# A change to a kernel

A Trainium2 kernel in raw Bass. Each change is traced through the code before it is run; then its result is given, and at the end why.

## The inputs

From the reference program:

~~~python
kernel_name = 'mk_sandwich_d2_jaxref_r4_0d4db4'
~~~

The reference program's inputs, by name, type and shape:

~~~text
L0_attn_x: float32 [2, 2048, 256]
L0_attn_rms1_w: float32 [256]
L0_attn_rms2_w: float32 [256]
L0_attn_W_in: float32 [1024, 256]
L0_attn_conv_w: float32 [512, 1, 4]
L0_attn_conv_b: float32 [512]
L0_attn_W_xproj: float32 [96, 512]
L0_attn_W_dt: float32 [512, 64]
L0_attn_b_dt: float32 [512]
L0_attn_A_log: float32 [512, 16]
L0_attn_D_skip: float32 [512]
L0_attn_W_out: float32 [256, 512]
L0_attn_W_router: float32 [8, 256]
L0_attn_gate_w: float32 [8, 512, 256]
L0_attn_up_w: float32 [8, 512, 256]
L0_attn_down_w: float32 [8, 256, 512]
L0_ffn_W_r: float32 [256, 256]
L0_ffn_W_k: float32 [256, 256]
L0_ffn_W_v: float32 [256, 256]
L0_ffn_mu_r: float32 [256]
L0_ffn_mu_k: float32 [256]
L1_attn_w_qkv: float32 [768, 256]
L1_attn_b_qkv: float32 [768]
L1_attn_w_o: float32 [256, 256]
L1_attn_b_o: float32 [256]
L1_ffn_ln1_weight: float32 [256]
L1_ffn_ln1_bias: float32 [256]
L1_ffn_ln2_weight: float32 [256]
L1_ffn_ln2_bias: float32 [256]
L1_ffn_qkv_weight: float32 [384, 256]
L1_ffn_proj_weight: float32 [256, 256]
L1_ffn_router_weight: float32 [8, 256]
L1_ffn_moe_w1: float32 [8, 256, 512]
L1_ffn_moe_w2: float32 [8, 512, 256]
~~~

## The kernel

This version passes the check below. Parts that the changes do not touch are left out, as marked.

~~~python
import concourse.bass as bass
from concourse import mybir
from contextlib import ExitStack
fp32 = mybir.dt.float32
bf16 = mybir.dt.bfloat16
i32 = mybir.dt.int32
u32 = mybir.dt.uint32
ALU = mybir.AluOpType
ACT = mybir.ActivationFunctionType
AX = mybir.AxisListType
P = 128
D = 256
DC = D // P
B, L = 2, 2048
TILES = B * L // P
BT = L // P
ED = 512
EC = ED // P
NS = 16
R = 64
KC = 4
T = 512
TJ = T // P
NB = L // T
E = 8
# ... lines 26 to 32 stand in the diff
    a, b, i = unit
    return per * b + off if i is None else i * (per * a) + (per * b + off)
class Link:
    def __init__(self, eng, sem, base=0, pad=None):
        self.eng, self.sem, self.n, self.base, self.pad = eng, sem, 0, base, pad
    def __call__(self, ins, padded=False):
        self.n += 1
        ins.then_inc(self.sem, 1)
        self.eng.wait_ge(self.sem, self.base + self.n)
# ... lines 42 to 49 left out
    def sb(self, name, shape, dt=fp32):
        return self.ctx.enter_context(self.nc.sbuf_tensor(f"{self.tag}_{name}", shape, dt))
    def ps(self, name, shape, dt=fp32):
        return self.ctx.enter_context(self.nc.psum_tensor(f"{self.tag}_{name}", shape, dt))
    def sem(self, name):
        s = self.nc.alloc_semaphore(name=f"{self.tag}_{name}")
        self.sems.append(s)
        return s
# ... lines 58 to 61 left out
class Persistent:
    def __init__(self, nc, ctx):
        m = Mem(nc, ctx, "k", None)
        self.sems = []
        self.ident = m.sb("ident", [P, P])
        self.H = m.sb("hidden", [P, TILES, D])
        self.LG = m.sb("logits", [P, TILES, E])
        self.MU = m.sb("row_mean", [P, TILES])
        self.R2 = m.sb("row_scale", [P, TILES])
# ... lines 71 to 75 left out
        self.zero2 = m.sb("zero2", [P, DC])
# ... lines 77 to 84 stand in the diff
        block = ctx.enter_context(nc.Block())
        @block.gpsimd
        def _(pool):
            pool.memset(per.ident[:], 0.0).then_inc(s, 1)
            pool.wait_ge(s, 1)
            pool.affine_select(out=per.ident[:], in_=per.ident[:], compare_op=ALU.not_equal, fill=1.0,
                               base=0, pattern=[[-1, P]], channel_multiplier=1).then_inc(s, 1)
            pool.memset(per.MU[:], 0.0).then_inc(s, 1)
            pool.memset(per.zero2[:], 0.0).then_inc(s, 1)
            pool.wait_ge(s, 4)
def mamba_phase(nc, io, per):
    H, LG, R2, ident = per.H, per.LG, per.R2, per.ident
    NBUF = 4
    with ExitStack() as ctx:
# ... lines 99 to 126 left out
        hn = shared[:].rearrange("p (a d) -> p a d", d=D)
# ... lines 128 to 137 left out
        hs = [m.sb(f"hs{k}", [P, EC, T]) for k in range(NBUF)]
        carry = m.sb("carry", [P, 2, EC, NS])
        acc = [m.sb(f"acc{s}", [P, TJ, ED]) for s in range(2)]
        part = m.sb("part", [P, TJ // 2, ED])
        w_m = hs[0][:, 0:DC, :]
        taps = hs[1]
        dA = [m.ps(f"dA{c}", [P, T]) for c in range(EC)]
# ... lines 145 to 147 left out
        s_w = m.sem("weights")
# ... lines 149 to 156 stand in the diff
        s_pv = m.sem("variance")
# ... lines 158 to 161 left out
        s_rr = m.sem("rms")
        s_hn = m.sem("hn")
        s_xn = m.sem("layer_norm")
        s_halo = m.sem("halo")
        s_full = {"X": m.sem("x_task_full"), "Y": m.sem("y_task_full")}
        s_free = {"X": m.sem("x_task_free"), "Y": m.sem("y_task_free")}
# ... lines 168 to 227 left out
        def added_count(U, n, j):
# ... lines 229 to 235 stand in the diff
            return (2, hf, i)
# ... lines 237 to 240 left out
        block = ctx.enter_context(nc.Block())
        @block.sync
        def _(sp):
            xv = io["L0_attn_x"].rearrange("b (j p) d -> p (b j) d", p=P)
            sp.dma_start(xl[:], xv[:, 0:TJ, :]).then_inc(s_x, 16)
            sp.dma_start(w_m, io["w_in"][:, :, 0:ED]).then_inc(s_wm, 16)
            sp.dma_start(taps[:], io["conv_w"]).then_inc(s_wm, 16)
            for t, n in ((rms1, "rms1"), (conv_b, "conv_b"), (w_proj, "w_proj0"), (w_dt, "w_dt"), (b_dt, "b_dt"),
# ... lines 249 to 258 stand in the diff
            def load_b(n, s):
                sp.dma_start(b_bc[:, n % NBUF, :], io["b_rows"][s, n:n + 1, :].broadcast_to([P, T])).then_inc(s_bl[n % NBUF], 16)
# ... lines 261 to 266 left out
            with sp.Fori(0, NB) as i:
                for hf in range(2):
                    U = unit(i, hf)
                    F = after(U)
                    for n in range(NS):
                        if n == 1:
                            t0 = i * TJ + (BT if hf == 0 else TJ)
                            sp.wait_ge(s_xn, lin(U, 1, 1))
                            sp.dma_start(xl[:], xv[:, bass.ds(t0, TJ), :]).then_inc(s_x, 16)
# ... lines 276 to 281 stand in the diff
                            sp.wait_ge(s_bst, lin(F, 32, 32))
# ... lines 283 to 289 stand in the diff
            pool.memset(eps_rms[:], EPS_RMS).then_inc(s_const, 1)
            pool.memset(z[1][:], 0.0).then_inc(s_prep, 1)
            pool.memset(acc[1][:], 0.0).then_inc(s_prep, 1)
            pool.memset(xc[1][:], 0.0).then_inc(s_prep, 1)
            pool.memset(H[:, BT - TJ:BT, :], 0.0).then_inc(s_prep, 1)
            pool.sem_inc(s_add, NO)
# ... lines 296 to 336 left out
            with pool.Fori(0, NB) as i:
                for hf in range(2):
                    U = unit(i, hf)
                    F = after(U)
                    tile0 = i * TJ + (BT - TJ if hf == 0 else 0)
                    for n in range(NS):
                        if n == 2:
# ... lines 344 to 351 stand in the diff
                        for q in range(2):
                            product(U, n + 1, q, hf if n + 1 < NS else 1 - hf)
                            add(U, n, 2 * q + 1, hf if n else 1 - hf)
                        if n == 12:
                            rms(tile0, lambda per_: lin(U, per_, per_))
# ... lines 357 to 366 left out
        def _(act):
# ... lines 368 to 384 left out
            def evac(name, U, F, s, silu=False):
# ... lines 386 to 405 left out
                elif name == "dt":
                    if U is not None:
                        act.wait_ge(s_bst, lin(U, 32, 32))
                    act.activation(dbc[:], ps[0:R + 2 * NS, :], ACT.Copy).then_inc(done, 1)
# ... lines 410 to 412 left out
                elif name == "ct":
                    act.activation(c_tok[s][:], ps[:, 0:TJ * ROWS].rearrange("p (a n) -> p a n", n=ROWS)[:, :, R + NS:],
                                   ACT.Copy).then_inc(done, 1)
                elif name in ("g0", "g1"):
                    act.activation(h2T_of(s)[:, k, :], ps[:], ACT.Copy, scale=per.rms2[:, k:k + 1]).then_inc(done, 1)
            def copy_x1(tile0):
# ... lines 419 to 424 stand in the diff
                act.activation(z[1 - s][:], z[1 - s][:], ACT.Silu).then_inc(s_zc, 1)
                for c in range(EC - 1):
# ... lines 427 to 430 left out
            def softplus_exp(F, s):
                act.wait_ge(s_sp, lin(F, EC + 1, EC))
                act.activation(u[s][:], u[s][:], ACT.Exp, scale=-1.0).then_inc(s_sp, 1)
            def softplus_round(F, s):
                act.wait_ge(s_sp, lin(F, EC + 1, EC + 1))
# ... lines 436 to 484 left out
            with act.Fori(0, NB) as i:
                for hf in range(2):
                    U = unit(i, hf)
                    F = after(U)
                    tile0 = i * TJ + (BT - TJ if hf == 0 else 0)
# ... lines 490 to 502 left out
                    for n in range(NS):
# ... lines 504 to 509 left out
                        act.activation(carry[:, here, :, (n - 1) % NS], hs[(n - 1) % NBUF][:, :, T - 1],
                                       ACT.Copy).then_inc(s_carry, 1)
                        if n == 0:
                            layer_norms(U, i * TJ + BT * hf)
                        for name in MID_ACT.get(n, []):
                            task(name)
                        factor(U, n + 1, 1, there)
# ... lines 517 to 527 stand in the diff
            end = (0, 2 * NB, None)
# ... lines 529 to 542 stand in the diff
                for j in range(TJ):
# ... lines 544 to 569 left out
                dve.tensor_tensor(z[s][:, c, :], (fx if b == "X" else fy)[:], z[s][:, c, :], ALU.mult).then_inc(s_free[b], 1)
# ... lines 571 to 618 left out
            with dve.Fori(0, NB) as i:
                link = Link(dve, s_d, i * PER_D + pre, pad)
                for hf in range(2):
                    U = unit(i, hf)
                    F = after(U)
                    tile0 = i * TJ + (BT - TJ if hf == 0 else 0)
# ... lines 625 to 646 left out
                            residual(1, fx, tile0).then_inc(s_free["X"], 1)
# ... lines 648 to 689 left out
        def _(pe):
# ... lines 691 to 793 left out
            pe.wait_ge(s_da, 2 * NB * NS * EC + EC)
            for c in range(EC):
                output(dA[c], c, 1).then_inc(s_yl, 1)
            pe.wait_ge(s_yg, EC)
            y_end = len(FSEQ["Y"]) + 2 * NB * len(SEQ["Y"])
            for q, name in enumerate(("o0", "o1", "g0", "g1", "r")):
                pe.wait_ge(s_free["Y"], y_end + q)
                if name == "g0":
# ... lines 802 to 811 stand in the diff
        prob = m.sb("prob", [P, TILES, E])
        rsum = m.sb("rsum", [P, TILES])
        v8 = m.sb("v8", [P, TILES, 8])
        i8 = m.sb("i8", [P, TILES, 8], u32)
# ... lines 816 to 819 left out
        before = m.sb("before", [P, P], bf16)
# ... lines 821 to 825 left out
        cnt_i = m.sb("cnt_i", [P, E], i32)
        tiles_f = m.sb("tiles_f", [P, E])
# ... lines 828 to 848 stand in the diff
        def _(sp):
            n = load_weights(sp, s_wl)
# ... lines 851 to 878 stand in the diff
            def wide(a):
                return a.unsqueeze(2).broadcast_to([P, TILES, E])
            link(dve.tensor_reduce(out=mx[:], in_=LG[:], axis=AX.X, op=ALU.max))
            dve.tensor_tensor(prob[:], LG[:], wide(mx[:]), ALU.subtract).then_inc(s_mx, 1)
            dve.wait_ge(s_e, 1)
            link(dve.tensor_reduce(out=rsum[:], in_=prob[:], axis=AX.X, op=ALU.add))
            link(dve.reciprocal(rsum[:], rsum[:]))
            link(dve.tensor_tensor(prob[:], prob[:], wide(rsum[:]), ALU.mult))
# ... lines 887 to 890 left out
                last = dve.max_index(i8[:, j, :], v8[:, j, :], prob[:, j, :])
# ... lines 892 to 898 stand in the diff
            link(ins)
# ... lines 900 to 902 left out
            for e in range(E):
                last = dve.tensor_tensor_scan(upto[:, e, :], onesf[:], tot[:, :, e], 0.0, ALU.mult, ALU.add)
# ... lines 905 to 909 left out
            link(dve.tensor_tensor_scan(cum[:], onesf[:, 0:E], tiles_f[:], 0.0, ALU.mult, ALU.add))
            link(dve.tensor_tensor(base[:], cum[:], tiles_f[:], ALU.subtract))
            link(dve.tensor_scalar(base[:], base[:], float(P), None, ALU.mult))
            link(dve.tensor_tensor(pos[:], upto[:].rearrange("p e a -> p a e"), tot, ALU.subtract))
            link(dve.tensor_tensor(pos[:], pos[:], rank_ps[:].rearrange("p (a e) -> p a e", e=E), ALU.add))
# ... lines 915 to 945 stand in the diff
        hT = [m.sb(f"hT{k}", [P, FC, P]) for k in range(2)]
        ys = [m.sb(f"ys{k}", [P, D]) for k in range(2)]
        x_ps = m.ps("x", [P, DC, P])
        u_ps = [m.ps(f"u{k}", [P, FF]) for k in range(2)]
# ... lines 950 to 956 stand in the diff
        s_up = m.sem("up")
# ... lines 958 to 962 left out
        s_ys = m.sem("y_copied")
        block = ctx.enter_context(nc.Block())
        def at(s, off=0, per_=1):
# ... lines 966 to 971 stand in the diff
            fours, rest = divmod(NSTEP - first - last_steps, 4)
            assert rest == 0
            with eng.Fori(0, fours) as i:
                for q in range(4):
# ... lines 976 to 996 stand in the diff
        def _(act):
            def head(s, k, n):
                act.wait_ge(s_up, at(s, 1))
                if n is None or n >= 2:
                    act.wait_ge(s_h if w_gate is not None else s_hp, at(s, -1))
# ... lines 1002 to 1005 left out
            def tail(s, k, n):
                act.wait_ge(s_hp, at(s, 1))
# ... lines 1008 to 1010 left out
            def body(s, k, n):
                head(s, k, n)
                if n != 0:
                    tail((s[0], s[1] - 1, s[2]), 1 - k, None if n is None else n - 1)
# ... lines 1015 to 1017 left out
        def _(dve):
            def x_in(s, k, n):
# ... lines 1020 to 1031 left out
            def body(s, k, n):
                x_in(s, k, n)
                if n != 0:
                    p, kp, np_ = (s[0], s[1] - 1, s[2]), 1 - k, None if n is None else n - 1
                    if w_gate is not None:
                        dve.wait_ge(s_gs, at(p, 1))
                        if np_ is None or np_ >= 2:
                            dve.wait_ge(s_hp, at(p, -1))
                        dve.tensor_tensor(h[kp][:], gs[kp][:], u_ps[kp][:], ALU.mult).then_inc(s_h, 1)
                    if n is None or n >= 3:
                        y_out((s[0], s[1] - 3, s[2]), 1 - k, None if n is None else n - 3)
            steps(dve, 8, body, 3)
            if w_gate is not None:
                p, kp = (0, NSTEP - 1, None), (NSTEP - 1) % 2
                dve.wait_ge(s_gs, NSTEP)
                dve.wait_ge(s_hp, NSTEP - 2)
                dve.tensor_tensor(h[kp][:], gs[kp][:], u_ps[kp][:], ALU.mult).then_inc(s_h, 1)
            for s in range(NSTEP - 3, NSTEP):
                y_out((0, s, None), s % 2, s)
# ... lines 1051 to 1061 stand in the diff
                pe.wait_ge(s_xT, at(s, 1))
                if n is None or n >= 2:
                    pe.wait_ge(s_h, at(s, -1))
# ... lines 1065 to 1086 left out
            def body(s, k, n):
                if n != NSTEP - 1:
                    x_in((s[0], s[1] + 1, s[2]), 1 - k, None if n is None else n + 1)
                up(s, k, n)
                if n != 0:
                    turn((s[0], s[1] - 1, s[2]), 1 - k, None if n is None else n - 1)
                    if n != 1:
                        down((s[0], s[1] - 2, s[2]), k, None if n is None else n - 2)
# ... lines 1095 to 1098 left out
class Residual:
    def __init__(self, m, per, x, again=True, twice=False):
        self.per, self.x, self.again, self.twice = per, x, again, twice
# ... lines 1102 to 1116 left out
        self.s_sc = m.sem("r_scaled")
# ... lines 1118 to 1124 left out
        link(last, padded=True)
# ... lines 1126 to 1138 left out
    def scale(self, act, U, s):
        act.wait_ge(self.s_rs, lin(U, 1, 1))
        for j in range(TJ):
            last = act.activation(self.r[s][:, j, :], self.r[s][:, j, :], ACT.Identity,
                                  scale=self.rs[s][:, j:j + 1], bias=self.nb[s][:, j:j + 1])
        last.then_inc(self.s_sc, 1)
    def add(self, dve, link, U, s, t0, old=None):
# ... lines 1146 to 1155 left out
        link(last, padded=True)
        for j in range(TJ):
            last = dve.bn_aggr(self.agg2[:, j, :], self.st2[:, j, :])
        link(last, padded=True)
        dve.tensor_copy(self.per.MV[:, bass.ds(t0, TJ), :], self.agg2[:])
        last = dve.tensor_scalar(self.v2[s][:, 0, :], self.agg2[:, :, 1], EPS_LN, None, ALU.add)
        if self.twice:
            last = dve.tensor_scalar(self.v2[s][:, 1, :], self.agg2[:, :, 1], 1.0 + EPS_LN, EPS_LN * EPS_LN, ALU.mult, ALU.add)
        last.then_inc(self.s_v2, 1)
    def final(self, pool, U, s, t0):
        pool.wait_ge(self.s_v2, lin(U, 1, 1))
        pool.tensor_tensor(self.per.RS[:, bass.ds(t0, TJ)], self.v2[s][:, 0, :], self.half[:], ALU.pow)
# ... lines 1168 to 1182 stand in the diff
        s_d = m.sem("chain")
# ... lines 1184 to 1213 stand in the diff
            if store is None:
                res.final(pool, (0, NU - 1, None), (NU - 1) % 2, (NU - 1) * TJ)
        @block.scalar
        def _(act):
            for u in range(NU):
                res.scale(act, (0, u, None), u % 2)
        @block.vector
        def _(dve):
            link = Link(dve, s_d, 0, pad)
            def add(u):
                if x_in is not None:
# ... lines 1225 to 1238 stand in the diff
                    add(u - 1)
            add(NU - 1)
def pipelined(body, head, tail, eng, after_loop=None):
# ... lines 1242 to 1255 left out
def tile0_of(U):
    a, b, i = U
    t = (b % 2) * BT + (b // 2) * TJ
    return t if i is None else i * TJ + t
def normalised(dve, out, per, x, t0, width=D):
    for j in range(TJ):
        last = dve.tensor_scalar(out[:, j, 0:width], x[:, t0 + j, :], per.MV[:, t0 + j, 0:1], per.RS[:, bass.ds(t0 + j, 1)],
                                 ALU.subtract, ALU.mult)
    return last
def channel_mix_phase(nc, io, per, x):
    with ExitStack() as ctx:
        m = Mem(nc, ctx, "c", per.sems)
        res = Residual(m, per, x)
# ... lines 1269 to 1291 left out
        s_r = m.sem("r")
# ... lines 1293 to 1297 left out
        block = ctx.enter_context(nc.Block())
        @block.sync
        def _(sp):
            for t, n in ((w_r, "w_r"), (w_k, "w_k"), (w_v, "w_v"), (mu, "mu")):
                sp.dma_start(t[:], io[n]).then_inc(s_w, 16)
            sp.wait_ge(s_w, 64)
# ... lines 1304 to 1309 left out
            def body(U, s, n):
                if n is None or n >= 2:
                    res.scale(act, shifted(U, -2), s)
                act.wait_ge(s_k, lin(U, 1, 1))
                act.activation(ka[s][:], k_ps[:], ACT.Relu).then_inc(s_relu, 1)
                act.wait_ge(s_relu, lin(U, 1, 1))
                act.activation(ka[s][:], ka[s][:], ACT.Square).then_inc(s_ka, 1)
                if n != 2 * NB - 1:
                    copy_aT(shifted(U, 1), 1 - s)
                act.wait_ge(s_r, lin(U, 1, 1))
                act.activation(sig[s][:], r_ps[:], ACT.Sigmoid).then_inc(s_sig, 1)
# ... lines 1321 to 1325 left out
        def _(pool):
            res.constants(pool)
            def body(U, s, n):
                res.inverse(pool, U, s)
                if n != 0:
                    res.final(pool, shifted(U, -1), 1 - s, tile0_of(shifted(U, -1)))
            last = (0, 2 * NB - 1, None)
            pipelined(body, lambda: None, lambda: res.final(pool, last, 1, tile0_of(last)), pool)
# ... lines 1334 to 1418 left out
def attention_matrix_phase(nc, io, per, x):
    with ExitStack() as ctx:
# ... lines 1421 to 1434 left out
        rows = [m.sb(f"rows{b}", [1, 2, D]) for b in range(B)]
# ... lines 1436 to 1441 left out
        s_c = m.sem("const")
        s_a = m.sem("a")
        s_g = m.sem("gram")
# ... lines 1445 to 1448 left out
        block = ctx.enter_context(nc.Block())
        @block.sync
        def _(sp):
            for t, n in ((w_kT, "att_w_kT"), (w_vT, "att_w_vT"), (w_q, "att_w_q"), (w_oT, "att_w_oT"),
                         (b_rows, "att_b_rows"), (b_q, "att_b_q")):
                sp.dma_start(t[:], io[n]).then_inc(s_w, 16)
            sp.wait_ge(s_w, N_W)
        @block.gpsimd
        def _(pool):
            pool.iota(head_i[:], pattern=[[1, D]], base=0, channel_multiplier=0).then_inc(s_c, 1)
            pool.iota(row_i[:], pattern=[[0, D]], base=0, channel_multiplier=1).then_inc(s_c, 1)
            pool.memset(zero[:], 0.0).then_inc(s_c, 1)
            for s in range(2):
                pool.memset(a[s][:, :, D:], 1.0).then_inc(s_c, 1)
        @block.vector
        def _(dve):
# ... lines 1465 to 1473 left out
            for b in range(B):
                with dve.Fori(0, NB // 2) as i:
                    for k in range(2):
                        dve.wait_ge(s_g, i * 2 + (b * NB + k + 1))
                        t0 = i * (2 * TJ) + (b * BT + k * TJ)
# ... lines 1479 to 1553 left out
        res = Residual(m, per, x, twice=True)
# ... lines 1555 to 1560 left out
        s_c = m.sem("ones")
# ... lines 1562 to 1567 left out
        block = ctx.enter_context(nc.Block())
        @block.gpsimd
        def _(pool):
            pool.memset(ones[:], 1.0).then_inc(s_c, 1)
            res.constants(pool)
            def body(U, s, n):
                res.inverse(pool, U, s)
                if n != 0:
                    res.final(pool, shifted(U, -1), 1 - s, tile0_of(shifted(U, -1)))
            last = (0, 2 * NB - 1, None)
            pipelined(body, lambda: None, lambda: res.final(pool, last, 1, tile0_of(last)), pool)
# ... lines 1579 to 1585 left out
            def body(U, s, n):
                if n != 2 * NB - 1:
                    copy_aT(shifted(U, 1), 1 - s)
                act.wait_ge(s_o, lin(U, 1, 1))
                if n is None or n >= 2:
                    act.wait_ge(res.s_x, lin(U, 1, -1))
                act.activation(res.r[s][:], o_ps[s][:], ACT.Copy).then_inc(s_cp, 1)
                if n != 0:
                    res.scale(act, shifted(U, -1), 1 - s)
# ... lines 1595 to 1650 left out
def pair_attention_phase(nc, io, per, x):
    N = 2 * NB
    Q = 2
    with ExitStack() as ctx:
# ... lines 1655 to 1664 left out
        part = m.sb("part", [P, 2, Q, D])
# ... lines 1666 to 1681 left out
        s_n = m.sem("normed")
# ... lines 1683 to 1693 left out
        block = ctx.enter_context(nc.Block())
# ... lines 1695 to 1697 left out
        def _(sp):
            for t, n in ((w_qkv, "w_qkv"), (w_proj, "w_proj"), (ln_w, "ln1_w"), (ln_b, "ln1_b")):
                sp.dma_start(t[:], io[n]).then_inc(s_w, 16)
            sp.wait_ge(s_w, 64)
# ... lines 1702 to 1729 left out
        def _(dve):
            link = [Link(dve, s_d, 0, pad)]
            def norm(U, s):
                t0 = tiles(U)
# ... lines 1734 to 1767 left out
            def hidden(U, s):
                t0 = tiles(U)
# ... lines 1770 to 1850 left out
def router_phase(nc, io, per):
    with ExitStack() as ctx:
        m = Mem(nc, ctx, "r", per.sems)
        w = m.sb("w", [P, DC, E])
        n2 = [m.sb(f"n{s}", [P, TJ, D]) for s in range(2)]
# ... lines 1856 to 1864 left out
        s_n = m.sem("normed")
        s_t = m.sem("transposed")
# ... lines 1867 to 1878 stand in the diff
            pool.wait_ge(s_half, 1)
            pool.wait_ge(s_v, 2)
            def body(U, s, n):
                t = bass.ds(tile0_of(U), TJ)
                pool.tensor_tensor(per.R2[:, t], v[:, t], half[:], ALU.pow).then_inc(s_pw, 1)
            pipelined(body, lambda: None, lambda: None, pool)
        @block.vector
        def _(dve):
            def norm(U, s):
                t0 = tile0_of(U)
# ... lines 1889 to 1894 stand in the diff
                last.then_inc(s_n, 1)
            def body(U, s, n):
                if n is None or n + 2 < 2 * NB:
                    norm(shifted(U, 2), s)
                dve.wait_ge(s_l, lin(U, 1, 1))
                dve.tensor_copy(per.LG[:, bass.ds(tile0_of(U), TJ), :], l_ps[s][:]).then_inc(s_lc, 1)
            def head():
                dve.tensor_scalar(v[:], per.MV2[:, :, 1], EPS_LN, None, ALU.add).then_inc(s_v, 1)
                dve.tensor_copy(per.MU[:], per.MV2[:, :, 0]).then_inc(s_v, 1)
# ... lines 1904 to 1908 left out
        def _(act):
            act.wait_ge(s_w, 48)
            def body(U, s, n):
                act.wait_ge(s_t, lin(U, 1, 1))
                if n is None or n >= 2:
                    act.wait_ge(s_l, lin(U, 1, -1))
                for c in range(DC):
                    last = act.activation(nT[s][:, c, :], t_ps[:, c, :], ACT.Identity, scale=per.ln2_w[:, c:c + 1],
                                          bias=per.ln2_b[:, c:c + 1])
                last.then_inc(s_nT, 1)
            pipelined(body, lambda: None, lambda: None, act)
# ... lines 1920 to 1930 left out
            def body(U, s, n):
                if n != 2 * NB - 1:
                    turn(shifted(U, 1), 1 - s)
                pe.wait_ge(s_nT, lin(U, 1, 1))
                if n is None or n >= 2:
                    pe.wait_ge(s_lc, lin(U, 1, -1))
                for j in range(TJ):
                    for c in range(DC):
                        last = pe.matmul(l_ps[s][:, j, :], nT[s][:, c, j * P:(j + 1) * P], w[:, c, :], start=c == 0, stop=c == DC - 1)
                last.then_inc(s_l, 1)
# ... lines 1941 to 1982 left out
def moe_block(nc, io, per, tag, names, ff_gated, scale, shift):
    with ExitStack() as ctx:
# ... lines 1985 to 1988 left out
        def load(sp, sem):
            pairs = [(w_up, names[0])] + ([(w_gate, names[2])] if ff_gated else []) + [(w_down, names[1])]
            for t, n in pairs:
                sp.dma_start(t[:], io[n]).then_inc(sem, 16)
            return 16 * len(pairs)
        routing_phase(nc, io, per, tag + "r", load)
        moe_phase(nc, io, per, tag + "e", w_up, w_gate, w_down, scale, shift)
def program(nc, io):
    with ExitStack() as ctx:
        per = Persistent(nc, ctx)
# ... lines 1999 to 2003 left out
        X = late.sb("residual", [P, TILES, D])
        per.AM = late.sb("attention_matrix", [P, B, DC, D])
        per.AR = late.sb("attention_row", [1, B, D])
        xv = io["L0_attn_x"].rearrange("b (j p) d -> p (b j) d", p=P)
# ... lines 2008 to 2017 left out
def kernel(**inputs):
# ... lines 2019 to 2023 left out
# ... lines 2024 to 2031 stand in the diff
~~~

## The check

Each version is built for the chip and then run in the instruction-level simulator with its race detector on. The run must end, and the outputs must be finite and agree with the reference within bounds. A version can fail by a data race, a semaphore race, a deadlock, NaN or inf, wrong values, a read of memory that it has not written, or a refusal by the build. The simulator fills memory that was never written with NaN and refuses most reads of bytes that still belong to an earlier tile.

## Change 1, to the kernel above

~~~diff
--- before.py
+++ after.py
@@ -26,7 +26,8 @@
 FF = 512
 FC = FF // P
 STEPS = 2 * TILES + E - 1
-SLOTS = -(-STEPS // 8) * 8 * P
+NP = -(-STEPS // 8) * 8
+PAIRS = 2 * TILES
 EPS_LN = 1e-5
 EPS_RMS = 1e-6
 def lin(unit, per, off):
@@ -77,8 +78,9 @@
         self.ln2_w = m.sb("ln2_w", [P, DC])
         self.ln2_b = m.sb("ln2_b", [P, DC])
         self.top = m.sb("top", [P, TILES, 2])
-        self.slot = m.sb("slot", [P, 2, TILES], u32)
-        self.plan = m.sb("plan", [1, SLOTS // P], i32)
+        self.token = m.sb("token", [P, NP], u32)
+        self.pair = m.sb("pair", [P, NP], u32)
+        self.plan = m.sb("plan", [1, NP], i32)
 def init_phase(nc, per):
     with ExitStack() as ctx:
         s = Mem(nc, ctx, "i", per.sems).sem("ident")
@@ -149,8 +151,8 @@
         s_wm = m.sem("conv_weights")
         s_wx = m.sem("tap_weights")
         s_x = m.sem("x_loaded")
-        s_zf = m.sem("slots_zeroed")
-        s_zero = m.sem("zeros_ready")
+        s_rows = m.sem("rows_normed")
+        s_rst = m.sem("rows_stored")
         s_const = m.sem("constants")
         s_prep = m.sem("prepared")
         s_mv = m.sem("moments")
@@ -229,7 +231,7 @@
             return lin(U, ADDS, NO * (n - 1 if n > 1 else 0) + OFF.index(j) + 1 + NO)
         ROWS = R + 2 * NS
         N_WEIGHTS = 16 * 11
-        N_PREP = 1 + EC + 7
+        N_PREP = 1 + EC + 8
         PER_D = 2 * (2 + 2)
         SCANNED, TURNED, KEPT = EC, 8, 2 * NS
         def unit(i, hf):
@@ -249,10 +251,8 @@
                          (a_log, "a_log"), (d_skip, "d_skip"), (w_out, "w_out"), (per.rms2, "rms2"), (w_router, "w_router0")):
                 sp.dma_start(t[:], io[n]).then_inc(s_w, 16)
             sp.dma_start(w_z[:], io["w_in"][:, :, ED:]).then_inc(s_w, 16)
-            sp.wait_ge(s_zero, 1)
-            zv = io["slots"].rearrange("(n p a) d -> n p (a d)", p=P, a=8)
-            for n in range(SLOTS // 1024):
-                sp.dma_start(zv[n], hs[NBUF - 1][:].rearrange("p a b -> p (a b)")).then_inc(s_zf, 16)
+            rv = io["norm_rows"].rearrange("(t p) d -> p t d", p=P)
+            sp.sem_inc(s_rst, 16)
             def store_b(s, q):
                 rows = slice(q * NS // 2, (q + 1) * NS // 2)
                 sp.dma_start(io["b_rows"][s, rows, :], dbc[R + q * NS // 2:R + (q + 1) * NS // 2, :]).then_inc(s_bst, 16)
@@ -276,6 +276,10 @@
                         if n == NS - NBUF:
                             sp.wait_ge(s_free["Y"], count("dt", U))
                             store_b(1 - hf, 0)
+                        if n == NS - 1:
+                            tile0 = i * TJ + (BT - TJ if hf == 0 else 0)
+                            sp.wait_ge(s_rows, lin(U, 1, 1))
+                            sp.dma_start(rv[:, bass.ds(tile0, TJ), :], hn).then_inc(s_rst, 16)
                         sp.wait_ge(s_dbx, lin(U, 2 * NS, 2 * n + 2))
                         if n == NS - NBUF:
                             store_b(1 - hf, 1)
@@ -283,7 +287,9 @@
                         load_b((n + NBUF) % NS, hf if n + NBUF < NS else 1 - hf)
             for k in range(NBUF):
                 sp.wait_ge(s_bl[k], 16 * (2 * NB * (NS // NBUF) + 1))
-            sp.wait_ge(s_zf, 16 * (SLOTS // 1024))
+            sp.wait_ge(s_rows, 2 * NB + 1)
+            sp.dma_start(rv[:, TILES - TJ:, :], hn).then_inc(s_rst, 16)
+            sp.wait_ge(s_rst, 16 * (2 * NB + 2))
         @block.gpsimd
         def _(pool):
             pool.memset(halfneg[:], -0.5).then_inc(s_const, 1)
@@ -344,8 +350,6 @@
                             front_power(F)
                         if n == NS - 1:
                             pool.wait_ge(s_u, lin(F, 2, 2))
-                        if n + 1 == NBUF - 1 and hf == 0:
-                            pool.wait_ge(s_zf, 16 * (SLOTS // 1024))
                         pool.wait_ge(s_turn, lin(U, NS * TJ, TJ * (n - 1) + TURNED))
                         pool.wait_ge(s_carry, lin(U, NS, n - 1 + KEPT))
                         pool.wait_ge(s_bl[(n + 1) % NBUF], loaded(U, n + 1))
@@ -419,6 +423,11 @@
                 for j in range(TJ):
                     last = act.activation(x1[:, j, :], H[:, bass.ds(tile0 + j, 1), :].rearrange("p a d -> p (a d)"), ACT.Copy)
                 last.then_inc(s_h1, 1)
+            def norm_rows(tile0):
+                for j in range(TJ):
+                    last = act.activation(hn[:, j, :], H[:, bass.ds(tile0 + j, 1), :].rearrange("p a d -> p (a d)"), ACT.Copy,
+                                          scale=R2[:, bass.ds(tile0 + j, 1)])
+                last.then_inc(s_rows, 1)
             def silus(U, F, s):
                 for name in ("z2", "z3"):
                     act.wait_ge(s_free[side(name)], count(name, before(U)))
@@ -517,11 +526,17 @@
                         weighted(U, n, 3, here)
                         if n == 9:
                             act.wait_ge(s_free[side("o1")], count("o1", U))
+                        if n == 2:
+                            act.wait_ge(s_rst, lin(U, 16, 16))
+                        if n == 14:
+                            act.wait_ge(s_rr, lin(U, 1, 1))
                         factor(U, n + 1, 2, there)
                         if n == 1:
                             moments(F)
                         if n == 2:
                             norms(F)
+                        if n == 14:
+                            norm_rows(tile0)
                         for name in END_ACT.get(n, []):
                             task(name)
                         factor(U, n + 1, 3, there)
@@ -529,14 +544,17 @@
             for j in OFF:
                 weighted(end, 0, j, 1)
             act.wait_ge(s_free["Y"], len(FSEQ["Y"]) + 2 * NB * len(SEQ["Y"]) + 2)
+            act.wait_ge(s_rst, 16 * (2 * NB + 1))
             copy_x1(TILES - TJ)
             for name in ("g0", "g1"):
                 k = int(name[-1])
                 act.wait_ge(s_full["Y"], len(FSEQ["Y"]) + 2 * NB * len(SEQ["Y"]) + 3 + k)
                 act.activation(h2T_of(1)[:, k, :], fy[:], ACT.Copy, scale=per.rms2[:, k:k + 1]).then_inc(s_free["Y"], 1)
+            act.wait_ge(s_rr, 2 * NB + 1)
+            norm_rows(TILES - TJ)
         @block.vector
         def _(dve):
-            dve.memset(hs[NBUF - 1][:], 0.0).then_inc(s_zero, 1)
+            dve.memset(hs[NBUF - 1][:], 0.0).then_inc(s_prep, 1)
             link = Link(dve, s_d, 0, pad)
             def stats(F):
                 dve.wait_ge(s_x, lin(F, 16, 16))
@@ -802,10 +820,10 @@
                     pe.wait_ge(s_h1, 2 * NB + 1)
                 run(name, None, F0, 1, fy).then_inc(s_full["Y"], 1)
 def routing_phase(nc, io, per, tag, load_weights):
-    H, LG = per.H, per.LG
+    LG = per.LG
     G = TILES * E
-    NP = SLOTS // P
-    NBUF = 16
+    CH = 4
+    PT = PAIRS // CH
     with ExitStack() as ctx:
         m = Mem(nc, ctx, tag, per.sems)
         mx = m.sb("mx", [P, TILES])
@@ -828,21 +846,34 @@
         cum = m.sb("cum", [P, E])
         base = m.sb("base", [P, E])
         hit = m.sb("hit", [P, TILES, E])
-        slot_f = m.sb("slot_f", [P, 2, TILES])
+        slot_f = m.sb("slot_f", [P, PAIRS])
+        slot_i = m.sb("slot_i", [P, 2, PAIRS], i32)
+        col = m.sb("col", [P, PAIRS], bf16)
+        row = m.sb("row", [P, PAIRS], bf16)
+        lanes = m.sb("lanes", [P, P], bf16)
+        number = m.sb("number", [P, PAIRS], bf16)
+        part = m.sb("part", [P, 1])
+        in_row = m.sb("in_row", [P, PAIRS, P], bf16)
+        in_col = m.sb("in_col", [P, PAIRS, NP], bf16)
+        marks = m.sb("marks", [P, PAIRS, 2, NP], bf16)
+        who = m.sb("who", [P, NP])
+        none = m.sb("none", [P, NP])
+        whose = m.sb("whose", [P, NP])
         step_i = m.sb("step_i", [1, NP])
         plan_f = m.sb("plan_f", [1, NP])
-        rows = [m.sb(f"rows{k}", [P, D]) for k in range(NBUF)]
         rank_ps = m.ps("rank", [P, G])
         total_ps = m.ps("total", [P, G])
+        who_ps = m.ps("who_ps", [P, 2, NP])
         s_c = m.sem("const")
         s_d = m.sem("chain")
         s_mx = m.sem("shifted")
         s_e = m.sem("exp")
         s_pick = m.sem("picks")
         s_rank = m.sem("ranks")
-        s_slot = m.sem("slots")
-        s_row = m.sem("rows")
-        s_sc = [m.sem(f"scattered{k}") for k in range(NBUF)]
+        s_col = m.sem("in_column")
+        s_mark = m.sem("marked")
+        s_lane = m.sem("marked_lane")
+        s_who = m.sem("who")
         s_wl = m.sem("expert_weights")
         block = ctx.enter_context(nc.Block())
         @block.sync
@@ -851,28 +882,27 @@
             sp.wait_ge(s_wl, n)
         @block.gpsimd
         def _(pool):
-            link = Link(pool, s_c)
             pool.iota(lane[:], pattern=[[1, E]], base=0, channel_multiplier=0, allow_small_or_imprecise_dtypes=True).then_inc(s_c, 1)
             pool.iota(step_i[:], pattern=[[1, NP]], base=0, channel_multiplier=0, allow_small_or_imprecise_dtypes=True).then_inc(s_c, 1)
             pool.memset(ones[:], 1.0).then_inc(s_c, 1)
             pool.memset(before[:], 1.0).then_inc(s_c, 1)
             pool.memset(onesf[:], 1.0).then_inc(s_c, 1)
-            pool.wait_ge(s_c, 5)
+            pool.iota(lanes[:], pattern=[[1, P]], base=0, channel_multiplier=0, allow_small_or_imprecise_dtypes=True).then_inc(s_c, 1)
+            pool.iota(number[:], pattern=[[1, PAIRS]], base=1, channel_multiplier=0, allow_small_or_imprecise_dtypes=True).then_inc(s_c, 1)
+            pool.iota(part[:], pattern=[[0, 1]], base=0, channel_multiplier=1, allow_small_or_imprecise_dtypes=True).then_inc(s_c, 1)
+            pool.wait_ge(s_c, 8)
             pool.affine_select(out=before[:], in_=before[:], compare_op=ALU.is_gt, fill=0.0,
                                base=0, pattern=[[1, P]], channel_multiplier=-1).then_inc(s_c, 1)
-            pool.wait_ge(s_c, 6)
-            pool.wait_ge(s_slot, 1)
-            for j in range(TILES):
-                pool.wait_ge(s_row, j + 1)
-                for k in range(2):
-                    pool.indirect_dma_start(io["slots"], bass.IndirectOffsetOnAxis(ap=per.slot[:, k, j:j + 1], axis=0),
-                                            rows[j % NBUF][:], None).then_inc(s_sc[j % NBUF], 16)
-            for k in range(NBUF):
-                pool.wait_ge(s_sc[k], 32 * TILES // NBUF)
+            pool.wait_ge(s_c, 9)
         @block.scalar
         def _(act):
             act.wait_ge(s_mx, 1)
             act.activation(prob[:], prob[:], ACT.Exp).then_inc(s_e, 1)
+            act.wait_ge(s_c, 9)
+            for q in range(CH):
+                t = slice(q * PT, (q + 1) * PT)
+                act.wait_ge(s_col, q + 1)
+                act.activation(marks[:, t, 0, :], in_col[:, t, :], ACT.Copy, scale=part[:, 0:1]).then_inc(s_lane, 1)
         @block.vector
         def _(dve):
             link = Link(dve, s_d)
@@ -892,7 +922,7 @@
             link(last)
             dve.tensor_copy(per.top[:], v8[:, :, 0:2])
             link(dve.tensor_copy(idx[:], i8[:, :, 0:2]))
-            dve.wait_ge(s_c, 6)
+            dve.wait_ge(s_c, 9)
             for k in range(2):
                 ins = dve.tensor_tensor(one_hot[k][:], lane[:].unsqueeze(1).broadcast_to([P, TILES, E]),
                                         wide(idx[:, :, k]), ALU.is_equal)
@@ -915,31 +945,54 @@
             link(dve.tensor_tensor(pos[:], pos[:], base[:].unsqueeze(1).broadcast_to([P, TILES, E]), ALU.add))
             for k in range(2):
                 link(dve.tensor_tensor(hit[:], pos[:], one_hot[k][:], ALU.mult))
-                link(dve.tensor_reduce(out=slot_f[:, k, :], in_=hit[:], axis=AX.X, op=ALU.add))
-            dve.tensor_copy(per.slot[:], slot_f[:]).then_inc(s_slot, 1)
-            for j in range(TILES):
-                if j >= NBUF:
-                    dve.wait_ge(s_sc[j % NBUF], 32 * (j // NBUF))
-                dve.tensor_scalar(rows[j % NBUF][:], H[:, j, :], per.MU[:, j:j + 1], per.R2[:, j:j + 1],
-                                  ALU.subtract, ALU.mult).then_inc(s_row, 1)
+                link(dve.tensor_reduce(out=slot_f[:, k * TILES:(k + 1) * TILES], in_=hit[:], axis=AX.X, op=ALU.add))
+            link(dve.tensor_copy(slot_i[:, 0, :], slot_f[:]))
+            dve.tensor_scalar(slot_i[:, 1, :], slot_i[:, 0, :], 7, None, ALU.arith_shift_right)
+            link(dve.tensor_scalar(slot_i[:, 0, :], slot_i[:, 0, :], P - 1, None, ALU.bitwise_and))
+            dve.tensor_copy(row[:], slot_i[:, 0, :])
+            link(dve.tensor_copy(col[:], slot_i[:, 1, :]))
+            for q in range(CH):
+                t = slice(q * PT, (q + 1) * PT)
+                dve.tensor_tensor(in_col[:, t, :], lanes[:, 0:NP].unsqueeze(1).broadcast_to([P, PT, NP]),
+                                  col[:, t].unsqueeze(2).broadcast_to([P, PT, NP]), ALU.is_equal).then_inc(s_col, 1)
+                dve.tensor_tensor(in_row[:, t, :], lanes[:].unsqueeze(1).broadcast_to([P, PT, P]),
+                                  row[:, t].unsqueeze(2).broadcast_to([P, PT, P]), ALU.is_equal)
+                dve.wait_ge(s_col, q + 1)
+                dve.tensor_tensor(marks[:, t, 1, :], in_col[:, t, :], number[:, t].unsqueeze(2).broadcast_to([P, PT, NP]),
+                                  ALU.mult).then_inc(s_mark, 1)
             link(dve.tensor_scalar(plan_f[:], step_i[:], cum[0:1, 0:1], None, ALU.is_ge))
             for e in range(1, E):
                 link(dve.scalar_tensor_tensor(out=plan_f[:], in0=step_i[:], scalar=cum[0:1, e:e + 1], in1=plan_f[:],
                                               op0=ALU.is_ge, op1=ALU.add))
             link(dve.tensor_scalar(plan_f[:], plan_f[:], float(E - 1), None, ALU.min))
             link(dve.tensor_copy(per.plan[:], plan_f[:]))
+            dve.wait_ge(s_who, 1)
+            link(dve.tensor_copy(whose[:], who_ps[:, 0, :]))
+            link(dve.scalar_tensor_tensor(out=who[:], in0=who_ps[:, 1, :], scalar=float(P), in1=whose[:],
+                                          op0=ALU.mult, op1=ALU.add))
+            link(dve.tensor_scalar(none[:], who[:], float(P), float(PAIRS * P + P), ALU.is_lt, ALU.mult))
+            link(dve.scalar_tensor_tensor(out=who[:], in0=who[:], scalar=float(-P), in1=none[:], op0=ALU.add, op1=ALU.add))
+            link(dve.tensor_copy(per.pair[:], who[:]))
+            link(dve.tensor_scalar(per.token[:], per.pair[:], TILES * P - 1, None, ALU.bitwise_and))
         @block.tensor
         def _(pe):
-            pe.wait_ge(s_c, 6)
+            pe.wait_ge(s_c, 9)
             pe.wait_ge(s_pick, 1)
             flat = picks[:].rearrange("p a e -> p (a e)")
             pe.matmul(rank_ps[:], before[:], flat, start=True, stop=True)
             pe.matmul(total_ps[:], ones[:], flat, start=True, stop=True).then_inc(s_rank, 1)
+            for q in range(CH):
+                pe.wait_ge(s_mark, q + 1)
+                pe.wait_ge(s_lane, q + 1)
+                for t in range(q * PT, (q + 1) * PT):
+                    last = pe.matmul(who_ps[:], in_row[:, t, :], marks[:, t, :, :], start=t == 0, stop=t == PAIRS - 1)
+            last.then_inc(s_who, 1)
 def moe_phase(nc, io, per, tag, w_up, w_gate, w_down, scale, shift):
     NSTEP = STEPS
+    NX, LAG = 4, 6
     with ExitStack() as ctx:
         m = Mem(nc, ctx, tag, per.sems)
-        xs = [m.sb(f"xs{k}", [P, D]) for k in range(2)]
+        xs = [m.sb(f"xs{k}", [P, D]) for k in range(NX)]
         xT = [m.sb(f"xT{k}", [P, DC, P]) for k in range(2)]
         gs = [m.sb(f"gs{k}", [P, FF]) for k in range(2)]
         h = [m.sb(f"h{k}", [P, FF]) for k in range(2)]
@@ -950,7 +1003,7 @@
         g_ps = [m.ps(f"g{k}", [P, FF]) for k in range(2)] if w_gate is not None else None
         h_ps = m.ps("hT", [P, FC, P])
         y_ps = [m.ps(f"y{k}", [P, D]) for k in range(2)]
-        s_ld = [m.sem(f"row_loaded{k}") for k in range(2)]
+        s_ld = [m.sem(f"row_loaded{k}") for k in range(NX)]
         s_st = [m.sem(f"row_stored{k}") for k in range(2)]
         s_xp = m.sem("x_transposed")
         s_xT = m.sem("xT")
@@ -966,6 +1019,8 @@
             return lin(s, per_, off)
         def same_parity(s):
             return 16 * (s[1] // 2) if s[2] is None else s[2] * (8 * s[0]) + 16 * (s[1] // 2)
+        def fetched(s):
+            return 16 * (s[1] // NX + 1) if s[2] is None else s[2] * (16 * s[0] // NX) + 16 * (s[1] // NX + 1)
         def steps(eng, first, body, last_steps):
             for s in range(first):
                 body((0, s, None), s % 2, s)
@@ -976,21 +1031,22 @@
                     body((4, first + q, i), (first + q) % 2, None)
             for s in range(NSTEP - last_steps, NSTEP):
                 body((0, s, None), s % 2, s)
-        xv = io["slots"].rearrange("(s p) d -> p s d", p=P)
-        yv = io["expert_rows"].rearrange("(s p) d -> p s d", p=P)
-        @block.sync
-        def _(sp):
-            def body(s, k, n):
-                if n is None or n >= 2:
-                    sp.wait_ge(s_xp, at(s, -1))
-                sp.dma_start(xs[k][:], xv[:, bass.ds(at(s), 1), :].rearrange("p s d -> p (s d)")).then_inc(s_ld[k], 16)
-            steps(sp, 2, body, 1)
         @block.gpsimd
         def _(pool):
-            def body(s, k, n):
-                pool.wait_ge(s_ys, at(s, 1))
-                pool.dma_start(yv[:, bass.ds(at(s), 1), :].rearrange("p s d -> p (s d)"), ys[k][:]).then_inc(s_st[k], 16)
-            steps(pool, 0, body, 3)
+            def gather(s):
+                if s >= NX:
+                    pool.wait_ge(s_xp, s - NX + 1)
+                pool.indirect_dma_start(xs[s % NX][:], None, io["norm_rows"],
+                                        bass.IndirectOffsetOnAxis(ap=per.token[:, s:s + 1], axis=0)).then_inc(s_ld[s % NX], 16)
+            def scatter(s):
+                pool.wait_ge(s_ys, s + 1)
+                pool.indirect_dma_start(io["expert_rows"], bass.IndirectOffsetOnAxis(ap=per.pair[:, s:s + 1], axis=0),
+                                        ys[s % 2][:], None).then_inc(s_st[s % 2], 16)
+            for t in range(NSTEP + LAG):
+                if t < NSTEP:
+                    gather(t)
+                if t >= LAG:
+                    scatter(t - LAG)
             for k in range(2):
                 pool.wait_ge(s_st[k], 16 * ((NSTEP + 1 - k) // 2))
         @block.scalar
@@ -1051,11 +1107,11 @@
         @block.tensor
         def _(pe):
             def x_in(s, k, n):
-                pe.wait_ge(s_ld[k], same_parity(s) + 16)
+                pe.wait_ge(s_ld[s[1] % NX], fetched(s))
                 if n is None or n >= 1:
                     pe.wait_ge(s_xT, at(s))
                 for c in range(DC):
-                    last = pe.transpose(x_ps[:, c, :], xs[k][:, c * P:(c + 1) * P], per.ident[:])
+                    last = pe.transpose(x_ps[:, c, :], xs[s[1] % NX][:, c * P:(c + 1) * P], per.ident[:])
                 last.then_inc(s_xp, 1)
             def up(s, k, n):
                 e = pe.value_load(per.plan[0:1, bass.ds(at(s), 1)], min_val=0, max_val=E - 1)
@@ -1168,15 +1224,15 @@
         if self.twice:
             pool.tensor_tensor(self.per.RS2[:, bass.ds(t0, TJ)], self.v2[s][:, 1, :], self.half[:], ALU.pow)
 def combine_phase(nc, io, per, tag, x, x_in=None, store=None):
-    NBUF = 8
+    NBUF = 3
     NU = TILES // TJ
     with ExitStack() as ctx:
         m = Mem(nc, ctx, tag, per.sems)
         res = Residual(m, per, x, again=store is None)
-        y = [m.sb(f"y{k}", [P, 2, D]) for k in range(NBUF)]
+        y = [m.sb(f"y{k}", [P, 2, TJ, D]) for k in range(NBUF)]
         xl = [m.sb(f"xl{k}", [P, TJ, D]) for k in range(2)]
         pad = m.sb("pad", [P, 8])
-        s_g = [m.sem(f"gathered{k}") for k in range(NBUF)]
+        s_g = [m.sem(f"rows_loaded{k}") for k in range(NBUF)]
         s_r = m.sem("row_used")
         s_xl = [m.sem(f"x_loaded{k}") for k in range(2)]
         s_o = m.sem("stored")
@@ -1184,30 +1240,32 @@
         block = ctx.enter_context(nc.Block())
         @block.sync
         def _(sp):
-            if x_in is not None:
-                for u in range(NU):
+            yv = io["expert_rows"][0:PAIRS * P, :].rearrange("(k t p) d -> p k t d", k=2, p=P)
+            def load(u):
+                if u >= NBUF:
+                    sp.wait_ge(s_r, (u - NBUF + 1) * TJ)
+                for k in range(2):
+                    sp.dma_start(y[u % NBUF][:, k], yv[:, k, u * TJ:(u + 1) * TJ, :]).then_inc(s_g[u % NBUF], 16)
+                if x_in is not None:
                     if u >= 2:
                         sp.wait_ge(res.s_x, u - 1)
                     sp.dma_start(xl[u % 2][:], x_in[:, u * TJ:(u + 1) * TJ, :]).then_inc(s_xl[u % 2], 16)
-            if store is not None:
-                for u in range(NU):
+            def put(u):
+                if store is not None:
                     sp.wait_ge(res.s_x, u + 1)
                     sp.dma_start(store[:, u * TJ:(u + 1) * TJ, :], x[:, u * TJ:(u + 1) * TJ, :]).then_inc(s_o, 16)
+            for u in range(NU):
+                load(u)
+                if u >= NBUF:
+                    put(u - NBUF)
+            for u in range(NU - NBUF, NU):
+                put(u)
+            if store is not None:
                 sp.wait_ge(s_o, 16 * NU)
         @block.gpsimd
         def _(pool):
             res.constants(pool)
-            def gather(u):
-                for j in range(u * TJ, (u + 1) * TJ):
-                    if j >= NBUF:
-                        pool.wait_ge(s_r, j - NBUF + 1)
-                    for k in range(2):
-                        pool.indirect_dma_start(y[j % NBUF][:, k, :], None, io["expert_rows"],
-                                                bass.IndirectOffsetOnAxis(ap=per.slot[:, k, j:j + 1], axis=0)).then_inc(s_g[j % NBUF], 16)
-            gather(0)
             for u in range(NU):
-                if u + 1 < NU:
-                    gather(u + 1)
                 res.inverse(pool, (0, u, None), u % 2)
                 if store is None and u:
                     res.final(pool, (0, u - 1, None), (u - 1) % 2, (u - 1) * TJ)
@@ -1225,14 +1283,17 @@
                     dve.wait_ge(s_xl[u % 2], 16 * (u // 2 + 1))
                 res.add(dve, link, (0, u, None), u % 2, u * TJ, xl[u % 2][:] if x_in is not None else None)
             for u in range(NU):
+                b = u % NBUF
+                dve.wait_ge(s_g[b], 32 * (u // NBUF + 1))
                 for q in range(TJ):
                     j = u * TJ + q
-                    b = j % NBUF
-                    dve.wait_ge(s_g[b], 32 * (j // NBUF + 1))
-                    link(dve.scalar_tensor_tensor(out=y[b][:, 0, :], in0=y[b][:, 0, :], scalar=per.top[:, j, 0:1],
-                                                  in1=per.H[:, j, :], op0=ALU.mult, op1=ALU.add))
-                    dve.scalar_tensor_tensor(out=res.r[u % 2][:, q, :], in0=y[b][:, 1, :], scalar=per.top[:, j, 1:2],
-                                             in1=y[b][:, 0, :], op0=ALU.mult, op1=ALU.add).then_inc(s_r, 1)
+                    last = dve.scalar_tensor_tensor(out=y[b][:, 0, q, :], in0=y[b][:, 0, q, :], scalar=per.top[:, j, 0:1],
+                                                    in1=per.H[:, j, :], op0=ALU.mult, op1=ALU.add)
+                link(last)
+                for q in range(TJ):
+                    j = u * TJ + q
+                    dve.scalar_tensor_tensor(out=res.r[u % 2][:, q, :], in0=y[b][:, 1, q, :], scalar=per.top[:, j, 1:2],
+                                             in1=y[b][:, 0, q, :], op0=ALU.mult, op1=ALU.add).then_inc(s_r, 1)
                 dve.wait_ge(s_r, (u + 1) * TJ)
                 res.stats(dve, link, (0, u, None), u % 2)
                 if u:
@@ -1867,12 +1928,21 @@
         s_nT = m.sem("nT")
         s_l = m.sem("logits_psum")
         s_lc = m.sem("logits")
+        s_rst = [m.sem(f"rows_stored{s}") for s in range(2)]
         block = ctx.enter_context(nc.Block())
         @block.sync
         def _(sp):
             for t, n in ((w, "w_router1"), (per.ln2_w, "ln2_w"), (per.ln2_b, "ln2_b")):
                 sp.dma_start(t[:], io[n]).then_inc(s_w, 16)
             sp.wait_ge(s_w, 48)
+            rv = io["norm_rows"].rearrange("(t p) d -> p t d", p=P)
+            def body(U, s, n):
+                t0 = tile0_of(U)
+                sp.wait_ge(s_n, lin(U, 1, 1))
+                sp.dma_start(rv[:, bass.ds(t0, TJ), :], n2[s][:]).then_inc(s_rst[s], 16)
+            pipelined(body, lambda: None, lambda: None, sp)
+            for s in range(2):
+                sp.wait_ge(s_rst[s], 16 * NB)
         @block.gpsimd
         def _(pool):
             pool.memset(half[:], -0.5).then_inc(s_half, 1)
@@ -1889,6 +1959,7 @@
                 dve.wait_ge(s_pw, lin(U, 1, 1))
                 if not (U[2] is None and U[1] < 2):
                     dve.wait_ge(s_t, lin(U, 1, -1))
+                    dve.wait_ge(s_rst[s], 16 * (U[1] // 2) if U[2] is None else U[2] * 16 + 16 * (U[1] // 2))
                 for j in range(TJ):
                     last = dve.tensor_scalar(n2[s][:, j, :], per.H[:, t0 + j, :], per.MU[:, bass.ds(t0 + j, 1)],
                                              per.R2[:, bass.ds(t0 + j, 1)], ALU.subtract, ALU.mult)
@@ -2024,8 +2095,8 @@
     io = {k[3:]: nc.dram_tensor(k, v.shape, mybir.dt.from_np(v.dtype), kind="ExternalInput").ap() for k, v in arrays.items()}
     io["out"] = nc.dram_tensor("out_dram", (B, L, D), fp32, kind="ExternalOutput").ap()
     io["b_rows"] = nc.dram_tensor("b_rows", (2, NS, T), fp32, kind="Internal").ap()
-    io["slots"] = nc.dram_tensor("sorted_rows", (SLOTS, D), fp32, kind="Internal").ap()
-    io["expert_rows"] = nc.dram_tensor("expert_rows", (STEPS * P, D), fp32, kind="Internal").ap()
+    io["norm_rows"] = nc.dram_tensor("norm_rows", (TILES * P, D), fp32, kind="Internal").ap()
+    io["expert_rows"] = nc.dram_tensor("expert_rows", (PAIRS * P + 1, D), fp32, kind="Internal").ap()
     program(nc, io)
     result = run_bass_kernel_spmd(nc, [arrays], core_ids=[0])
     return result.results[0]["out_dram"]
~~~

### Trace

1. Hunks in order.
 - Constants: `NP` = 72, `PAIRS` = 64, `SLOTS` gone (`STEPS` = 71, `TILES` = 32).
 - `Persistent`: `token` and `pair` `[P, 72]` u32 replace `slot`.
 - Mamba: `s_zf`/`s_zero` become `s_rows`/`s_rst`; `N_PREP` is one higher; SP stores `hn` to `norm_rows`; a pool wait goes; ACT gains `norm_rows`; the memset of `hs[3]` now increments `s_prep`.
 - Routing: one-hot tensors, bank tile `who_ps`, semaphores `s_col`, `s_mark`, `s_lane`, `s_who`; the row scatter goes.
 - MoE: four `xs`, gathers and scatters on pool, `fetched`.
 - Combine: three `y` buffers of four tiles, loaded by SP.
 - Router: SP stores `n2`, with `s_rst[s]`.
 - DRAM: `norm_rows` has 4096 rows, `expert_rows` 8193.

2. Mamba store count. SP starts `s_rst` at 16. ACT waits `lin(U, 16, 16)` at n = 2: 16 for unit 0, 32 for unit 1, 128 for unit 7. Each store follows `s_rows >= U+1`, and that `norm_rows` follows the previous store's full count, so one store is in flight at a time. The end waits are 144 = 16 + 8*16, then 160. These agree.

3. Tiles covered: hf = 0 gives 12, 16, 20, 24; hf = 1 gives 0, 4, 8, 12; the end gives 28. Tile 12 is stored first from the zeroed H and again in the last unit, behind several completed stores. All 32 tiles hold final rows.

4. Can SP at n = 15 block the ACT work it waits for? ACT produces `s_rows` at n = 14, where it computes factors for step 15. The B row for step 15 was loaded at SP's n = 11. Pool's `rms` runs at n = 12. No printed wait closes a cycle.

5. Sharing of `hn`: it is a view of `shared`. `norms(F)` sits after the `s_rst` wait at n = 2, and the end wait precedes `copy_x1`. At the end `g1` has waited on `s_full["Y"]` before `norm_rows`. In the loop, the placement of g0 and g1 is in omitted task lists, and the increments inside `rms` are omitted too. Nothing printed contradicts the order.

6. `hs[3]`: the memset contributes one `s_prep` increment, matching `N_PREP` 12 to 13. The removed pool wait protected the DMA reads of the zeros, which are also removed. The lines that wait on `s_prep` are left out.

7. Routing arithmetic. Pair t = k*32 + j at partition p has a slot; row = slot & 127, column = slot >> 7, at most 71. `marks[:, t, 0]` is p and `marks[:, t, 1]` is t + 1; both are at most 127 and exact in bf16. Each cell receives at most one pair, so `who = (t+1)*128 + p`. Subtracting 128 gives t*128 + p. An empty cell has who = 0, none = 8192 + 128 = 8320, result 8192, the last row of `expert_rows`. `token` = pair & 4095 gives j*128 + p, and 0 for an empty cell. All indices are in bounds.

8. Routing order. `slot_i[:, 1]` is computed by shifting `slot_i[:, 0]` without a link, and the next instruction overwrites `slot_i[:, 0]`. Is that a hazard? It is write-after-read on one engine: the Trainium skill (VectorE) says the next op does not start until the pipeline empties, though a next op that is not held starts earlier, and it warns that this is no visibility fence for a read after a write. Here the later op only writes what the earlier one reads; no wait between the two shows that it has been consumed, so this is likely but not certainly safe. The later read of `slot_i[:, 1]` follows the link on the newer instruction. `row` is likewise older than the linked `col`. `in_col` is waited through `s_col` before `marks`; `in_row` is older than `marks`, whose increment PE waits on.

9. ACT waits `s_c >= 9` and `s_col >= q+1`. It writes plane 0 and DVE plane 1 of `marks`, which are disjoint bytes. PE waits on both semaphores. The group on `who_ps` starts at t = 0 and stops at t = 63; output is 2*72*4 = 576 bytes, one bank. DVE reads it after `s_who`. Only one PSUM tensor input appears in each reading instruction. The new iotas are on pool, into SBUF; `affine_select` waits for all eight.

10. Space. New routing tiles are 16384 + 9216 + 18432 bytes plus about 2 KiB, against 16384 removed: about 29 KiB net growth. Weight shapes and the point where `late` opens are omitted, so a total cannot be formed. `who_ps` brings the printed PSUM tiles to three.

11. MoE gathers. Gather s waits `s_xp >= s-3`, so the transpose of s-4 has released `xs[s % 4]`. PE waits `fetched`: step 0 gives 16, step 4 gives 32; in the loop `i*16 + 16*((5+q)//4+1)` gives 48 for i = 0, q = 3, which is step 8's third load. Index 5+q modulo 4 agrees, since the loop advances four steps.

12. MoE deadlock? Before gather(t) the pool has issued scatter(t-7). Gather(t) needs transpose t-4, in PE body t-5. That needs PE down(t-8) in body t-6 and DVE `y_out(t-9)`, which needs scatter(t-11): already issued. Scatter(t-6) needs `y_out(t-6)` in DVE body t-3, needing gather(t-3): issued. At the tail t = 71 to 76 only scatters remain. The final counts are 16*36 and 16*35 for 71 steps. No cycle.

13. Scatter overlap. Padding cells all name row 8192, within one DMA and in consecutive DMAs. Scatter s+1 waits only for `s_ys`, so both may be in flight. The Trainium skill (DMA) warns that with repeated indices one write lands. Who reads row 8192? Combine takes `[0:PAIRS * P, :]`, so nobody does; values cannot suffer. Two unordered writes of one row are still possible. The old code likewise had several scatters in flight, but to disjoint rows. Whether the detector resolves indirect rows is not printed, so this remains a risk.

14. Real pairs each occur once, so rows 0 to 8191 are all written before combine. Padding gathers row 0, finite data.

15. Combine. Load u waits `s_r >= (u-2)*4` from u = 3, covering unit u-3. DVE waits 32, 32, 32, then 64: both DMAs in full. `link(last)` orders the four partial results before they are read. SP's `xl` load waits `s_x >= u-1`, met in DVE iteration u-1, whose y was already loaded. `put(u-3)` needs an earlier add. The last puts are 5, 6, 7; the count is 128.

16. Router. DVE refills `n2[s]` after `s_rst[s]` reaches 16*(index//2): unit 2 waits 16, unit 7 waits 48. SP waits for `s_n` first. The end wait is 64 = 16*NB per slot. MU and R2 match the old normalisation; in the first layer MU is zero, so `H*R2` is the same row.

17. Forecast. The printed counts, index arithmetic and buffer reuse all close. The riskiest new access is the repeated scatter to row 8192, closed for values by combine's `[0:PAIRS * P, :]`. Remaining risks, in order, are that overlap being reported as a race, the omitted task order around `hn`, and SBUF space. A pass is the likelier outcome.

Verdict before the run: it passes the check (chance of passing: 72 in 100).

### Result

The version failed with a data race.

~~~text
RaceCondition: Single-core race (core 0)
WRITE(expert_rows) without proper synchronization with prior op WRITE(expert_rows) that updates m0e_row_stored0 to 560, but this WRITE only waited on m0e_row_stored0 >= 544. Both are SDMA packets (numbered per (queue, engine) ring, over the whole run, in the order their producers registered them): prior is packets on SWDGE queue 0 (qPoolDynamic) engines 0,1,2,3,4,5,6,7,8,9,10,11,12,13,14,15 (#139 on engine 0); current is packets on SWDGE queue 0 (qPoolDynamic) engines 0,1,2,3,4,5,6,7,8,9,10,11,12,13,14,15 (#140 on engine 0): the two DMAs spray these bytes over their engines differently (or the [cut]
Prior Instruction I-6206 :  PL DMACopy out=[dt.float32@expert_rows_set:[[256, 8193], [1, 256]]] in=[dt.float32@m0e_ys0_set:[[256, 128], [1, 256]], dt.uint32@k_pair_set+68:[[72, 128], [1, 1]], R[Pool_last_index_6204]] queue=qPoolDynamic mode=Copy oob_is_err=True cce_op=AluOpType.bypass single_packet=False ant_dge_precooked=False  update:S[m0e_row_stored0]+=16
Current Instruction I-6210 :  PL DMACopy out=[dt.float32@expert_rows_set:[[256, 8193], [1, 256]]] in=[dt.float32@m0e_ys1_set:[[256, 128], [1, 256]], dt.uint32@k_pair_set+69:[[72, 128], [1, 1]], R[Pool_last_index_6208]] queue=qPoolDynamic mode=Copy oob_is_err=True cce_op=AluOpType.bypass single_packet=False ant_dge_precooked=False  update:S[m0e_row_stored1]+=16
~~~

## Trying a fix

Step 13: `scatter(68)` raises `m0e_row_stored0` to 560 = 16 * 35, but `scatter(69)` is covered only to 544, step 66. Columns 68 and 69 evidently both name padding row 8192. `scatter` must wait for its predecessor's full count on the other parity's semaphore.

~~~diff
--- before.py
+++ after.py
@@ -1041,4 +1041,6 @@
             def scatter(s):
                 pool.wait_ge(s_ys, s + 1)
+                if s >= 1:
+                    pool.wait_ge(s_st[(s - 1) % 2], 16 * ((s + 1) // 2))
                 pool.indirect_dma_start(io["expert_rows"], bass.IndirectOffsetOnAxis(ap=per.pair[:, s:s + 1], axis=0),
                                         ys[s % 2][:], None).then_inc(s_st[s % 2], 16)
~~~

Step 69 now waits for 16 * 35 = 560 on `s_st[0]`; step 1 waits for 16. Every scatter is issued after its predecessor has landed, so no two write row 8192 together. The wait needs only an issued DMA, so no cycle arises, and no space is added. Repeats of row 8192 inside one scatter remain, unread. Columns before 68 very likely held such repeats unreported. The greater risk is a later fault in `combine_phase` or `router_phase` that this race hid. Chance of passing: 85 in 100.

The patched version passed the check.

The pass bears out the ordering fault, and the patch cures it: each scatter now follows its predecessor's full count. It gives up the overlap of adjacent scatters, also where their rows are disjoint; distinct padding rows written in `per.pair` could have kept it, untested. Repeats of row 8192 inside one scatter remain and were not reported. The patched version was not run on a chip.

## Why change 1 failed

The deciding rule is the check's: two writes of the same DRAM bytes need an order, whether or not anyone reads them. The Trainium skill (DMA) agrees that sharing a queue gives none. Before the change the stores through `yv` went to disjoint rows, which was their protection. On a chip the values should not suffer, because combine reads only `[0:PAIRS * P, :]` (not run).

The trace in hindsight. Step 13 found the place: "Two unordered writes of one row are still possible." It then let "values cannot suffer" weigh against a checker that fails on unordered accesses whatever their value. It rightly left open whether the detector resolves indirect rows, but the forecast let that doubt count toward a pass.

The printed code already showed that padding is plentiful: `STEPS` is 71 while 8192 pairs fill 64 tiles, so seven tiles' worth of the scattered cells hold the padding index. Which adjacent columns both hold it depends on the data. The message names columns 68 and 69 of `pair` but no row; that the shared row is 8192 follows from steps 7 and 14, since real pairs each occur once.

Step 17 listed this overlap first among the risks yet forecast a pass. Its other two risks, the task order around `hn` and SBUF space, did not fail in the patched version. The counts in step 12 and the index arithmetic in step 7 hold.

To carry over. When a change replaces disjoint DMA stores by indirect scatters that send padding to one shared row, check that any two scatters that can both name that row are ordered, the later issued after a wait that covers the earlier one's full completion count, or that their padding rows differ. Two unordered writes of a row that nobody reads are still a race to this checker.
